# A change to a kernel

A Trainium2 kernel in raw Bass. Each change is traced through the code before it is run; then its result is given, and at the end why.

## The inputs

From the reference program:

~~~python
kernel_name = 'mk_decoder_postln_d2_seqx_r2_b5a53e'
~~~

The reference program's inputs, by name, type and shape:

~~~text
x: float32 [4, 1024, 512]
ctx_1024: float32 [4, 64, 512]
mask_Bx1xS2_if1: int32 [4, 1, 64]
L0_attn_Wq: float32 [512, 512]
L0_attn_Wk: float32 [512, 512]
L0_attn_Wv: float32 [512, 512]
L0_attn_Wo: float32 [512, 512]
L0_xattn_Wq: float32 [512, 512]
L0_xattn_bq: float32 [512]
L0_xattn_Wkv: float32 [512, 1024]
L0_xattn_bkv: float32 [1024]
L0_xattn_Wout: float32 [512, 512]
L0_xattn_bout: float32 [512]
L0_ffn_base_w: float32 [512, 512]
L0_ffn_base_b: float32 [512]
L0_ffn_lora_A: float32 [512, 8]
L0_ffn_lora_B: float32 [8, 8, 512]
L0_ffn_router_w: float32 [8, 512]
L0_ffn_router_b: float32 [8]
L1_attn_qkv_w: float32 [1536, 512]
L1_attn_qkv_b: float32 [1536]
L1_attn_proj_w: float32 [512, 512]
L1_attn_proj_b: float32 [512]
L1_ffn_w1: float32 [2048, 512]
L1_ffn_conv_w: float32 [2048, 1, 3]
L1_ffn_conv_b: float32 [2048]
L1_ffn_w2: float32 [512, 2048]
~~~

## The kernel

This version passes the check below. Parts that the changes do not touch are left out, as marked.

~~~python
from contextlib import ExitStack
import numpy as np
import concourse.bass as bass
from concourse import mybir
F32 = mybir.dt.float32
F32R = mybir.dt.float32r
BF16 = mybir.dt.bfloat16
F16 = mybir.dt.float16
F8 = mybir.dt.float8e4
I32 = mybir.dt.int32
ALU = mybir.AluOpType
ACT = mybir.ActivationFunctionType
AX = mybir.AxisListType
P = 128
B = 4
S = 1024
D = 512
H = 16
HD = D // H
C = D // P
G = P // HD
T = S // P
W = 2
WT = T // W
SK = 64
F = 2048
M = F // P
E8 = 8
SUB = 256
NSUB = S // SUB
DEPTH = 6
LAG = 3
LN_EPS = 1e-5
FLOW_EPS = 1e-6
NEG = -1e30
ROUND = 12582912.0
OFFSET = 1536.0
SCALE = float(HD) ** -0.5
LORA_SCALE = 2.0
STAGE_A, STAGE_B, STAGE_C, STAGE_D, STAGE_E, STAGE_F = range(6)
WEIGHTS = ["a_k", "a_q", "a_v", "a_o", "b_k", "b_v", "b_q", "b_o", "c_w", "d_q", "d_k", "d_v", "d_o"]
SLOTS = 4
AHEAD = 3
PER = {"a_maxed": 80, "a_recip": 8, "a_spread": 8, "attended": 32, "mixed_ready": 8, "b_attended": 8, "b_mixed": 8, "b_zeroed": 3,
# ... lines 45 to 51 left out
Q_SLOTS = 4
PROB_SLOTS = 8
TURN_SLOTS = 12
GROUPS = [[segs for segs in ([(2 * g, 0, 0), (2 * g, 2, P)], [(2 * g, 3, 0)], [(2 * g, 1, 0), (2 * g + 1, 1, 2 * P)],
                             [(2 * g + 1, 0, 0), (2 * g + 1, 2, P)], [(2 * g + 1, 3, 0)])] for g in range(C)]
GROUPS = [segs for of_g in GROUPS for segs in of_g]
ATTENDS = []
for _g in range(C):
    ATTENDS += [(5 * _g, 0), (5 * _g, 1), (5 * _g + 1, 0), (5 * _g + 2, 0), (5 * _g + 2, 1), (5 * _g + 3, 0), (5 * _g + 3, 1), (5 * _g + 4, 0)]
def attends_until(i):
    return max(ATTENDS.index((i, k)) for k in range(len(GROUPS[i]))) + 1
FIRST_PROJECTIONS = [("a_key", 0), ("a_query", 0), ("a_value", 0), ("a_key", 1), ("a_value", 1), ("a_query", 2),
                     ("a_value", 2), ("a_query", 1), ("a_value", 3), ("a_key", 2), ("a_query", 3), ("a_key", 3)]
HALVES = [(w, t, half) for w in range(W) for t in range(WT) for half in range(2)]
HALF_LAG = 2
HALF_SLOTS = 4
class Ring:
    def __init__(self, nc, now, banks, filled, freed):
        self.now, self.banks, self.filled, self.freed = now, banks, filled, freed
        self.names, self.taken = {}, 0
    def holds(self, name):
        return (self.now[0], name) in self.names
    def claim(self, pe, name):
        n = len(self.names)
        self.names[self.now[0], name] = n
        if n >= len(self.banks):
            pe.wait_ge(self.freed, n - len(self.banks) + 1)
        return self.banks[n % len(self.banks)]
    def drained(self, pe):
        if self.names:
            pe.wait_ge(self.freed, len(self.names))
    def take(self, eng, name):
        n = self.taken
        assert self.names[self.now[0], name] == n, (n, name)
        self.taken += 1
        eng.wait_ge(self.filled, n + 1)
        return self.banks[n % len(self.banks)]
    def peek(self, eng, name):
        n = self.names[self.now[0], name]
        eng.wait_ge(self.filled, n + 1)
        return self.banks[n % len(self.banks)]
    def bank(self, name):
        return self.banks[self.names[self.now[0], name] % len(self.banks)]
    def count(self, name):
        return self.names[self.now[0], name] + 1
def schedule(b):
    steps = [("a_begin",), ("weight", 3)]
# ... lines 99 to 155 left out
              ("d_spread", 0), ("d_total", 2), ("d_value", 2), ("d_turn", 3), ("d_spread", 1), ("d_total", 3), ("d_value", 3), ("d_turn", 4),
              ("d_value", 4), ("d_spread", 2), ("d_value", 5), ("d_turn", 5), ("d_value", 6), ("d_spread", 3), ("d_value", 7), ("d_turn", 6),
              ("d_turn", 7), ("d_sums2",), ("d_source", 0), ("d_source", 1), ("d_weigh", 0), ("d_weigh", 1), ("d_kv",)]
    steps += [("d_attend", 0, g) for g in range(C)] + [("d_out", 0, 0), ("d_out", 0, 1)]
    steps += [("d_attend", 1, g) for g in range(C)]
    steps += [("transpose", 4, t) for t in range(WT)] + [("e_score", 0)]
    steps += [("d_out", 1, 0), ("e_turn", 0), ("e_out", 0, 0), ("e_out", 0, 1), ("d_out", 1, 1)]
    if b < B - 1:
        steps += [("x_ahead",), ("weight_ahead", 0)]
    steps.append(("f_round", 0))
    steps += [("transpose", 4, t) for t in range(WT, T)]
    steps.append(("e_score", 1))
    if b < B - 1:
        steps += [("ahead", t) for t in range(WT)]
    steps += [("f_turn", 0, t) for t in range(WT)] + [("f_unit", 0)]
    at = {}
    for s in range(NSUB):
        last = s == NSUB - 1
        later = [(-4, ("f_absmax", s, 0)), (4, ("f_absmax", s, 1)), (6, ("f_abs", s)), (8, ("f_scale", s)),
                 (30, ("f_out", s, 0)), (31, ("f_out", s, 1)), (33, ("f_norm", s, 0)), (34, ("f_norm", s, 1))]
        later += [(8 if last else 8 + 2 * i, ("f_times", s, i)) for i in range(M // 2)]
        later += [(11 + 4 * k, ("f_quant", s, k)) for k in range(4)]
        later += [(16 + 4 * k + t, ("f_part", s, t, k)) for k in range(4) for t in range(2)]
        for offset, step in later:
            at.setdefault(M * (s + 1) + offset, []).append(step)
    for n, step in ((1, ("e_turn", 1)), (1, ("e_out", 1, 0)), (3, ("e_out", 1, 1)), (5, ("f_round", 1))):
        at.setdefault(n, []).append(step)
    if b < B - 1:
        for n, step in zip((1, 3, 5, 6, 10, 13, 19, 25, 31, 35, 41, 47), FIRST_PROJECTIONS):
            at.setdefault(n, []).append(("next", step))
        for t in range(WT, T):
            at.setdefault(3 + t, []).append(("ahead", t))
    for t in range(WT):
        at.setdefault(8 + t, []).append(("f_turn", 1, t))
    at.setdefault(8 + WT, []).append(("f_unit", 1))
    for n in range(NSUB * M):
        steps += [("f_begin",)] * (n == 0) + [("f_hidden", *divmod(n, M))] + at.pop(n, [])
    steps.append(("f_tail",))
    for n in sorted(at):
        steps += at[n]
    return [(b + 1, step[1]) if step[0] == "next" else (b, step) for step in steps]
def weight_rows(dram, i):
    return dram[WEIGHTS[i]].rearrange("(c p) n -> p c n", p=P)
def load_tokens(sp, x, sb, done):
    dst = sb["mixed"][:].rearrange("p w c n -> p (w c) n")
    for h in range(2):
        sp.dma_start(dst[:, WT * h:WT * h + WT, :], x.rearrange("(h t p) n -> h p t n", p=P, h=2)[h]).then_inc(done, 16)
def prologue(nc, ctx, dram, sb, banks, sems):
    def sem(name):
        return ctx.enter_context(nc.semaphore(name))
    loaded, ahead, turned, turn_taken, summed, rows, total, unit, cast, rounded, tern, colsum, zeroed = (sem(n) for n in (
        "constants_loaded", "first_loaded", "first_turned", "first_taken", "abs_summed", "abs_rows", "abs_total", "weight_unit", "constants_cast", "weights_rounded",
        "ternary_made", "column_sums", "zeroed"))
    chunk_loaded = [sem(f"ffn_chunk_loaded{n}") for n in range(2 * C)]
    w1f, w2f = sb["w1f"], sb["w2f"]
    with nc.Block() as block:
        @block.sync
        def _(sp):
            for c in range(C):
                sp.dma_start(w1f[:, c, :], dram["w1"].rearrange("(c p) n -> c p n", p=P)[c]).then_inc(chunk_loaded[c], 16)
            for c in range(C):
                sp.dma_start(w2f[:, 4 * c:4 * c + 4, :],
                             dram["w2"].rearrange("(c m p) n -> c p m n", p=P, m=4)[c]).then_inc(chunk_loaded[C + c], 16)
            for name, dst in (("c_ident", sb["ident"]), ("c_blocks", sb["blocks"]),
                              ("c_odd", sb["odd_rows"]), ("cw", sb["conv_w"]), ("cb", sb["conv_b"])):
                sp.dma_start(dst[:], dram[name]).then_inc(loaded, 16)
            sp.dma_start(sb["mask_f"][:], dram["c_masks"]).then_inc(loaded, 16)
            load_tokens(sp, dram["x"][0], sb, ahead)
            for i in range(AHEAD):
                sp.dma_start(sb["weights"][:, i], weight_rows(dram, i)).then_inc(sems[f"weight_loaded{i}"], 16)
        @block.gpsimd
        def _(pool):
            nc.gpsimd.memset(sb["ones"][:], 1.0).then_inc(zeroed, 1)
            nc.gpsimd.memset(sb["half_pow"][:], -0.5).then_inc(zeroed, 1)
            nc.gpsimd.memset(sb["ones16"][:], 1.0).then_inc(zeroed, 1)
            nc.gpsimd.memset(sb["row_ones"][:], 1.0).then_inc(zeroed, 1)
            nc.gpsimd.memset(sb["off16"][:], -OFFSET / P).then_inc(zeroed, 1)
            nc.gpsimd.memset(sb["ctx_rows"][:], 0.0).then_inc(zeroed, 1)
            nc.gpsimd.memset(sb["offset_col"][:], OFFSET).then_inc(zeroed, 1)
            nc.gpsimd.memset(sb["minus_round"][:], -ROUND).then_inc(zeroed, 1)
            nc.gpsimd.memset(sb["flow_eps"][:], FLOW_EPS).then_inc(zeroed, 1)
        @block.scalar
        def _(act):
            for i, w in enumerate((w1f, w2f)):
                src = w[:].rearrange("p a n -> p (a n)")
                for c in range(C):
                    act.wait_ge(chunk_loaded[i * C + c], 16)
                    if i + c:
                        act.wait_ge(summed, i * C + c)
                    nc.scalar.activation(sb["abs_scratch"][:], src[:, c * 2048:(c + 1) * 2048], ACT.Abs,
                                         accum_out=sb["abs_sum"][:, i * C + c:i * C + c + 1]).then_inc(summed, 1)
            act.wait_ge(loaded, 16 * 6)
            nc.scalar.copy(sb["ident16"][:], sb["ident"][:]).then_inc(cast, 1)
            nc.scalar.copy(sb["masks"][:], sb["mask_f"][:]).then_inc(cast, 1)
            for t in range(T):
                act.wait_ge(turned, t + 1)
                nc.scalar.copy(sb["xT"][:, :, P * t:P * t + P], banks[2 + t % 6].rearrange("p (c n) -> p c n", c=C))\
                    .then_inc(turn_taken, 1)
# ... lines 254 to 261 left out
        def _(dve):
# ... lines 263 to 281 left out
            dve.wait_ge(colsum, 1)
            nc.vector.tensor_copy(sb["col_sum"][:], banks[1]).then_inc(unit, 1)
        @block.tensor
        def _(pe):
            pe.wait_ge(zeroed, 9)
            for i in range(2):
                pe.wait_ge(rows, i + 1)
                nc.tensor.matmul(banks[0][:, 2 * i:2 * i + 1], sb["ones"][:], sb["abs_row"][:, i:i + 1],
                                 start=True, stop=True).then_inc(total, 1)
            pe.wait_ge(loaded, 16 * 6)
            pe.wait_ge(ahead, 16 * 2)
            for t in range(T):
                if t >= 6:
                    pe.wait_ge(turn_taken, t - 5)
                for c in range(C):
                    last = nc.tensor.transpose(banks[2 + t % 6][:, P * c:P * c + P],
# ... lines 298 to 304 left out
def sequence(nc, dram, sb, banks, sems):
    order = [step for b in range(B) for step in schedule(b)]
    q = sems
    now, feeding = [0], [False]
    act_ring = Ring(nc, now, banks[0:3], q["act_ring_filled"], q["act_ring_freed"])
    dve_ring = Ring(nc, now, banks[3:6], q["dve_ring_filled"], q["dve_ring_freed"])
    f_ring = Ring(nc, now, banks[0:1], q["f_ring_filled"], q["f_ring_freed"])
    first_taps = banks[1:3]
    a_ring = Ring(nc, now, [banks[i] for i in (0, 1, 2, 5, 7)], q["a_ring_filled"], q["a_ring_freed"])
    turn_ring = Ring(nc, now, banks[3:4], q["turn_ring_filled"], q["turn_ring_freed"])
    turn_act_ring = Ring(nc, now, banks[4:5], q["turn_act_ring_filled"], q["turn_act_ring_freed"])
    b_heads = (banks[6], banks[7])
    x, xT, ident, ones = sb["x"], sb["xT"], sb["ident"], sb["ones"]
# ... lines 318 to 325 left out
    def at(name, n):
        return now[0] * PER[name] + n
    def ring_of(name):
        for ring in (dve_ring, turn_ring, turn_act_ring, a_ring, f_ring):
            if ring.holds(name):
                return ring
        return act_ring
    def act_banks():
        return f_ring if feeding[0] else act_ring
    def taken(eng, name):
        ring = ring_of(name)
        eng.wait_ge(ring.freed, ring.count(name))
    def written(eng, name):
        ring = ring_of(name)
        eng.wait_ge(ring.filled, ring.count(name))
    def xT_ready(eng, stage, t):
        if stage > STAGE_A:
            taken(eng, ("transpose", stage, t))
        elif now[0] > 0:
            ring = f_ring if (now[0] - 1, ("ahead", t)) in f_ring.names else act_ring
            eng.wait_ge(ring.freed, ring.names[now[0] - 1, ("ahead", t)] + 1)
    def weight_ready(eng, name):
        i = WEIGHTS.index(name)
        slot = f"weight_loaded{i % SLOTS}"
        eng.wait_ge(q[slot], 16 * at(slot, i // SLOTS + 1))
    def turned_ring(j):
        return turn_act_ring if j % 2 else turn_ring
    def query(n):
        return sb["a_q"][:, n, :] if n < Q_SLOTS else sb["a_q_late"][:, n - Q_SLOTS, :]
    def query_ring(n):
        return act_banks() if n < Q_SLOTS else a_ring
    def a_turned(eng, i, j):
        if i >= TURN_SLOTS // G:
            eng.wait_ge(q["attended"], at("attended", attends_until(i - TURN_SLOTS // G)))
        return sb["turned"][:, (G * i + j) % TURN_SLOTS, 0:sum(P * (qc + 1) for _, qc, _ in GROUPS[i])]
    def counter(name, stage):
        late = stage >= STAGE_E
        return q[name + "_late" * late], T * (now[0] * (2 if late else 4) + stage - STAGE_E * late)
    def normed(eng, stage, tiles):
        done, before = counter("x_normed", stage)
        eng.wait_ge(done, before + tiles)
    def heads(c):
        return slice(c * P, (c + 1) * P)
    def tokens(w):
        return slice(w * D, (w + 1) * D)
    def half_tiles(h):
        return range(WT // 2 * h, WT // 2 * (h + 1))
    def half_window(w, h):
        return [WT * w + t for t in half_tiles(h)]
    def scale_hidden(engine, eng, s, i):
        taken(eng, ("f_scale", s))
        y = sb["f_y"][:, s % 2, 2 * i:2 * i + 2, :]
        if s == NSUB - 1 and i == 0:
            eng.wait_ge(q["f_scaled"], at("f_scaled", M // 2 * s))
        engine.tensor_tensor(y, y, sb["f_s2b"][:, None, :].broadcast_to([P, 2, SUB]), ALU.mult).then_inc(q["f_scaled"], 1)
    with nc.Block() as block:
        @block.tensor
        def _(pe):
            mm = nc.tensor.matmul
            def project(bank, weight, g, rhs, n):
                for c in range(C):
                    last = mm(bank[:, 0:n], weights[weight][:, c, heads(g)], rhs(c), start=(c == 0), stop=(c == C - 1))
                return last
            def rows(bank, lhsT, weight, stop=True):
                for c in range(C):
                    last = mm(bank, lhsT(c), weights[weight][:, c, :], start=(c == 0), stop=(stop and c == C - 1))
                return last
            def out_rows(stage, w, weight, tiles=range(WT)):
                weight_ready(pe, weight)
                for t in tiles:
                    bank = dve_ring.claim(pe, (f"{'abcdef'[stage]}_out", w * WT + t))
                    rows(bank, lambda c: sb["mixed"][:, w, c, heads(t)], weight).then_inc(dve_ring.filled, 1)
            def d_compact(bank, i, src, w):
                for g in range(C):
                    last = mm(bank[HD * g:HD * g + HD, :], sb["d_thin"][:, i, g, :], src[:, g, tokens(w)],
                              start=True, stop=True)
                last.then_inc(dve_ring.filled, 1)
            feeding[0] = False
            for now[0], step in order:
# ... lines 405 to 664 left out
                elif kind == "d_attend":
                    w, g = arg
                    mm(act_banks().claim(pe, ("d_sink", w, g)), sb["d_blk"][:, C + g, :], sb["d_qT"][:, g, tokens(w)],
                       start=True, stop=True).then_inc(act_banks().filled, 1)
                    taken(pe, ("d_kv", g))
                    mm(dve_ring.claim(pe, step), sb["d_blk"][:, g, :], sb["d_qn"][:, g, tokens(w)],
                       start=True, stop=True).then_inc(dve_ring.filled, 1)
                elif kind == "d_out":
                    w, h = arg
                    taken(pe, ("d_attend", w, C - 1))
                    out_rows(STAGE_D, w, "d_o", half_tiles(h))
                elif kind == "e_score":
                    w, = arg
                    xT_ready(pe, 4, WT * w + WT - 1)
                    bank = dve_ring.claim(pe, step)
                    for t in range(WT):
                        o = bank[:, SK * t:SK * t + SK]
                        first = w == 0 and t == 0
                        if first:
                            mm(o, sb["ident16"][:], mask_q[:, 0:SK], start=True, stop=False)
                        for c in range(C):
                            last = mm(o, xT[:, c, heads(WT * w + t)], sb["ctxT"][:, c, 0:SK],
                                      start=(c == 0 and not first), stop=(c == C - 1))
                    last.then_inc(dve_ring.filled, 1)
                elif kind == "e_turn":
                    w, = arg
                    pe.wait_ge(q["e_exp_ready"], at("e_exp_ready", w + 1))
                    bank = act_banks().claim(pe, step)
                    for t in range(WT):
                        last = nc.tensor.transpose(bank[:, heads(t)], sb["e_p"][:, w, t, :], ident[:])
                    last.then_inc(act_banks().filled, 1)
                elif kind == "e_out":
                    w, h = arg
                    taken(pe, ("e_turn", w))
                    for t in half_tiles(h):
                        mm(dve_ring.claim(pe, ("e_out", WT * w + t)), sb["e_pT"][:, heads(t)], sb["ctx_rows"][:],
                           start=True, stop=True).then_inc(dve_ring.filled, 1)
                elif kind == "f_turn":
                    w, t = arg
# ... lines 704 to 708 left out
                elif kind == "f_unit":
                    w, = arg
                    pe.wait_ge(q["f_diag_ready"], at("f_diag_ready", WT * (w + 1)))
                    mm(act_banks().claim(pe, step), ones[:], sb["f_diag"][:, w].rearrange("p a n -> p (a n)"),
                       start=True, stop=True).then_inc(act_banks().filled, 1)
                elif kind == "f_hidden":
                    s, m = arg
# ... lines 716 to 732 left out
                    pe.wait_ge(q["f_diag_ready"], at("f_diag_ready", WT * W + 2 * (s + 1)))
                    mm(act_banks().claim(pe, step)[:, 0:SUB], ones[:],
                       sb["f_diag"][:, s % W].rearrange("p a n -> p (a n)")[:, 0:SUB], start=True, stop=True)\
                        .then_inc(act_banks().filled, 1)
                elif kind == "f_part":
                    s, t, k = arg
                    bank = banks[6 + t]
                    if k == 0:
                        if s > 0:
                            pe.wait_ge(q["f_out_taken"], at("f_out_taken", 2 * s - 1 + t))
                        mm(bank, sb["off16"][:], sb["col_sum"][:], start=True, stop=False)
                    pe.wait_ge(q["f_hq_ready"], at("f_hq_ready", 4 * s + k + 1))
                    for m in range(4 * k, 4 * k + 4):
                        last = mm(bank, sb["f_hq"][:, s % 2, m, heads(t)], sb["w2"][:, m, :], start=False, stop=(m == M - 1))
                    if k == 3:
                        last.then_inc(q["f_out_filled"], 1)
        @block.scalar
        def _(act):
            run, copy = nc.scalar.activation, nc.scalar.copy
            def exponentials(i, heads_of):
                for j in heads_of:
                    slot = (G * i + j) % PROB_SLOTS
                    if i >= PROB_SLOTS // G:
                        written(act, ("a_turn", i - PROB_SLOTS // G, j))
                    bank = a_ring.take(act, ("a_score", i, j))
                    act.wait_ge(q["a_maxed"], at("a_maxed", G * i + j + 1))
                    for n, qc, o in GROUPS[i]:
                        keys = P * (qc + 1)
                        last = run(sb["prob"][:, slot, o:o + keys], bank[:, o:o + keys], ACT.Exp,
                                   bias=sb["neg_max"][:, n, qc, j:j + 1], accum_out=sb["a_sum"][:, n, qc, j:j + 1])
                    last.then_inc(a_ring.freed, 1)
            def silu(n):
                s, m = divmod(n, M)
                i = n % DEPTH
                act.wait_ge(q["f_conv_done"], at("f_conv_done", n + 2))
                if s >= 2 and m % 4 == 0:
                    act.wait_ge(q["f_hq_ready"], at("f_hq_ready", 4 * (s - 2) + m // 4 + 1))
                run(sb["f_y"][:, s % 2, m:m + 2, :], sb["f_a"][:, i:i + 2, :], ACT.Silu).then_inc(q["f_silu_done"], 1)
            feeding[0] = False
            for now[0], step in order:
# ... lines 773 to 858 left out
                elif kind == "d_turn":
                    t, = arg
                    copy(sb["mixed"][:, t // C, t % C, :], act_banks().take(act, step)).then_inc(act_banks().freed, 1)
                elif kind == "d_sums":
                    copy(sb["d_sel_r"][:], sb["d_sel"][:]).then_inc(q["d_halves_ready"], 1)
                elif kind == "d_total":
                    n, = arg
                    act.wait_ge(q["d_inverse_ready"], at("d_inverse_ready", n + 1))
                    if n >= 2:
                        written(act, ("d_spread", n - 2, C - 1))
                        act.wait_ge(q["d_halves_ready"], at("d_halves_ready", n))
                    run(sb["d_coarse"][:, n % 2, :], sb["d_inv"][:, n, :], ACT.Copy, scale=sb["odd_rows"][:]).then_inc(q["d_coarse_ready"], 1)
                elif kind == "d_source":
                    w, = arg
# ... lines 873 to 879 left out
                    if n >= 4:
                        taken(act, ("d_attend", 0, n - 4))
                    run(sb["d_inv"][:, n % 4, :], bank, ACT.Sigmoid, bias=sb["d_sink_const"][:, g:g + 1])\
                        .then_inc(act_banks().freed, 1)
                elif kind == "e_score":
                    w, = arg
                    taken(act, ("e_score", w))
                    if w == 0:
                        act.wait_ge(q["e_pad"], at("e_pad", 1))
                    run(sb["e_p"][:, w, :, 0:SK], sb["e_s"][:], ACT.Exp, scale=float(D) ** -0.5)\
                        .then_inc(q["e_exp_ready"], 1)
                elif kind == "e_turn":
                    w, = arg
                    copy(sb["e_pT"][:], act_banks().take(act, step)).then_inc(act_banks().freed, 1)
                elif kind == "f_turn":
                    w, t = arg
                    bank = act_banks().take(act, step).bitcast(BF16)
                    o = 1 + P * (WT * w + t)
                    copy(sb["f_xqT"][:, :, o:o + P], bank[:, 0:D].rearrange("p (c n) -> p c n", c=C)).then_inc(act_banks().freed, 1)
                elif kind == "f_unit":
                    w, = arg
                    copy(sb["f_unit"][:, 1 + D * w:1 + D * w + D], act_banks().take(act, step)).then_inc(act_banks().freed, 1)
                elif kind == "f_hidden":
                    s, m = arg
                    n = M * s + m
                    taken(act, step)
                    if n >= DEPTH:
                        act.wait_ge(q["f_silu_done"], at("f_silu_done", (n - DEPTH) // 2 + 1))
                    i = n % DEPTH
                    g = sb["f_g"][:, i, :]
# ... lines 910 to 913 left out
                    run(sb["f_z"][:, i, :], g[:, 1:SUB + 1], ACT.Identity, scale=sb["conv_w"][:, m, 1:2],
                        bias=sb["conv_b"][:, m:m + 1]).then_inc(q["f_tap_done"], 1)
                    if n >= LAG and n % 2 == 1:
                        silu(n - LAG)
                elif kind == "f_tail":
                    silu(NSUB * M - 2)
                elif kind == "f_scale":
                    copy(sb["f_s2b"][:], act_banks().take(act, step)[:, 0:SUB]).then_inc(act_banks().freed, 1)
                elif kind == "f_quant":
                    s, k = arg
# ... lines 924 to 929 left out
        def _(dve):
            v = nc.vector
            done = [0]
            def link(ins):
                done[0] += 1
                ins.then_inc(q["dve_step"], 1)
                dve.wait_ge(q["dve_step"], done[0])
            def step_of(ins):
                done[0] += 1
                ins.then_inc(q["dve_step"], 1)
                return done[0]
            def add_and_stats(stage, t, residual):
                if stage == STAGE_F:
                    dve.wait_ge(q["f_out_filled"], at("f_out_filled", t + 1))
                    residual(t, banks[6 + t % 2]).then_inc(q["f_out_taken"], 1)
                    dve.wait_ge(q["f_out_taken"], at("f_out_taken", t + 1))
                else:
                    bank = dve_ring.take(dve, (f"{'abcdef'[stage]}_out", t))
                    residual(t, bank).then_inc(dve_ring.freed, 1)
                    dve.wait_ge(dve_ring.freed, dve_ring.taken)
                link(v.bn_stats(sb["bn"][:, t, :], x[:, t, :]))
                v.bn_aggr(sb["stats"][:, t, :], sb["bn"][:, t, :]).then_inc(counter("stats_ready", stage)[0], 1)
            def normalise(stage, t):
                ready, before = counter("rstd_ready", stage)
                dve.wait_ge(ready, 2 * (before + t + 1))
                v.tensor_scalar(x[:, t, :], x[:, t, :], sb["stats"][:, t, 0:1], sb["rstd"][:, t:t + 1],
                                ALU.subtract, ALU.mult).then_inc(counter("x_normed", stage)[0], 1)
            def layer_norm(stage, tiles, residual):
                for i, t in enumerate(tiles):
                    add_and_stats(stage, t, residual)
                    if i:
                        normalise(stage, tiles[i - 1])
                normalise(stage, tiles[-1])
            def norm_tile(stage, t):
                add_and_stats(stage, t, add_rows(stage))
                if t > 0:
                    normalise(stage, t - 1)
                if t == T - 1:
                    normalise(stage, t)
            def add_rows(stage):
                def residual(t, bank):
                    if stage == STAGE_A:
                        dve.wait_ge(q[f"x_loaded{t // WT}"], 16 * (now[0] + 1))
                    if stage in (STAGE_B, STAGE_C, STAGE_D):
                        dve.wait_ge(q["bias_added"], at("bias_added", (stage - 1) * T + t + 1))
                    return v.tensor_tensor(x[:, t, :], bank, x[:, t, :], ALU.add)
                return residual
            def window(w):
                return range(WT * w, WT * w + WT)
            def eps_weights(sums, out, blocks):
                link(v.scalar_tensor_tensor(sb["d_tot"][:], sums[:, 0, :], FLOW_EPS, sums[:, 1, :], ALU.add, ALU.add))
                v.tensor_tensor(out, blocks, sb["d_tot"][:, :, None].broadcast_to([P, *out.shape[1:]]), ALU.mult)\
                    .then_inc(q["d_weights_ready"], 1)
            blocks = sb["blocks"][:, None, :].broadcast_to([P, C, P])
            thin_blocks = sb["blocks"][:].rearrange("p (r k) -> p r k", k=4)[:, None, :, 0].broadcast_to([P, C, HD])
            def maxima(i):
                for j in range(G):
                    bank = a_ring.peek(dve, ("a_score", i, j))
                    for n, qc, o in GROUPS[i]:
                        last = v.tensor_reduce(sb["neg_max"][:, n, qc, j:j + 1], bank[:, o:o + P * (qc + 1)],
                                               AX.X, ALU.max, negate=True)
                    last.then_inc(q["a_maxed"], 1)
            def last_tap(n):
                m, i = n % M, n % DEPTH
                dve.wait_ge(q["f_tap_done"], at("f_tap_done", 2 * n + 1))
                v.scalar_tensor_tensor(sb["f_a"][:, i, :], sb["f_g"][:, i, 2:SUB + 2], sb["conv_w"][:, m, 2:3],
                                       first_taps[n % 2][:, 0:SUB], ALU.mult, ALU.add)\
                    .then_inc(q["f_tap2_done"], 1)
            for now[0], step in order:
# ... lines 999 to 1161 left out
                elif kind == "d_weigh":
                    w, = arg
                    bank = dve_ring.take(dve, step)
                    for t in range(WT):
                        vt = sb["d_v"][:, WT * w + t, :].rearrange("p (h n) -> p h n", h=H)
                        e = bank[:, heads(t)].rearrange("p (h k) -> p h k", h=H)[:, :, 0:1].broadcast_to([P, H, HD])
                        last = v.tensor_tensor(vt, vt, e, ALU.mult)
                        last.then_inc(dve_ring.freed if t == WT - 1 else q["d_v_weighed"], 1)
                elif kind == "d_kv":
                    bank = dve_ring.take(dve, ("d_esum",))[:, 0:2 * C].rearrange("p (g w) -> p g w", w=W)
# ... lines 1172 to 1175 left out
                    for g in range(C):
                        bank = dve_ring.take(dve, ("d_kv", g))
                        v.scalar_tensor_tensor(sb["d_blk"][:, g, :], bank[:, 0:P], sb["d_fac"][:, g:g + 1],
                                               sb["blocks"][:], ALU.mult, ALU.mult).then_inc(dve_ring.freed, 1)
                elif kind == "d_attend":
                    w, g = arg
                    bank = dve_ring.take(dve, step)
                    taken(dve, ("d_sink", w, g))
                    v.tensor_tensor(sb["mixed"][:, w, g, :], bank, sb["d_inv"][:, g, :], ALU.mult)\
                        .then_inc(dve_ring.freed, 1)
                elif kind == "d_out":
                    layer_norm(STAGE_D, half_window(*arg), add_rows(STAGE_D))
                elif kind == "e_score":
                    w, = arg
                    bank = dve_ring.take(dve, step)[:, 0:SK * WT].rearrange("p (t k) -> p t k", t=WT)
                    if w == 1:
                        dve.wait_ge(q["e_exp_ready"], at("e_exp_ready", 1))
                    link(v.tensor_reduce(sb["e_mx"][:], bank, AX.X, ALU.max))
                    v.tensor_tensor(sb["e_s"][:], bank, sb["e_mx"][:, :, None].broadcast_to([P, WT, SK]), ALU.subtract)\
# ... lines 1195 to 1217 left out
                elif kind == "f_hidden":
# ... lines 1219 to 1224 left out
                    if n >= DEPTH:
                        dve.wait_ge(q["f_tap_done"], at("f_tap_done", 2 * (n - DEPTH + 1)))
                        dve.wait_ge(q["f_tap2_done"], at("f_tap2_done", n - DEPTH + 1))
                    v.tensor_tensor(sb["f_g"][:, n % DEPTH, :], bank[:, 0:SUB + 2],
# ... lines 1229 to 1272 left out
            def rstd(stage, tiles):
                stats, before = counter("stats_ready", stage)
                ready, _ = counter("rstd_ready", stage)
                for t in tiles:
                    n = before + t
                    pool.wait_ge(stats, n + 1)
                    g_.tensor_scalar(sb["var"][:, t:t + 1], sb["stats"][:, t, 1:2], LN_EPS, None, ALU.add).then_inc(ready, 1)
                    pool.wait_ge(ready, 2 * n + 1)
                    g_.tensor_tensor(sb["rstd"][:, t:t + 1], sb["var"][:, t:t + 1], sb["half_pow"][:], ALU.pow)\
                        .then_inc(ready, 1)
            def add_first_tap(n):
                pool.wait_ge(q["f_tap_done"], at("f_tap_done", 2 * n + 2))
                pool.wait_ge(q["f_tap2_done"], at("f_tap2_done", n + 1))
                a = sb["f_a"][:, n % DEPTH, :]
                g_.tensor_tensor(a, a, sb["f_z"][:, n % DEPTH, :], ALU.add).then_inc(q["f_conv_done"], 1)
# ... lines 1288 to 1368 left out
            def load(dst, src, done):
                sp.dma_start(dst, src).then_inc(q[done], 16)
# ... lines 1371 to 1423 left out
def place(nc):
    sb = {}
    at = [nc.sbuf_base + (-nc.sbuf_base) % 32]
    size = {F32: 4, F32R: 4, I32: 4, BF16: 2, F16: 2, F8: 1}
    def put(name, shape, dtype=F32):
        n = int(np.prod(shape)) * size[dtype]
        sb[name] = nc.alloc_sbuf_tensor_at(name, [P, *shape], dtype, offset=at[0])
        at[0] += n + (-n) % 32
# ... lines 1432 to 1436 left out
    put("row_ones", [P], BF16)
    put("ones", [P])
    put("ones16", [P], F16)
    put("off16", [P], F16)
    put("blocks", [P])
    put("odd_rows", [1])
    put("col_sum", [D], F16)
    put("conv_w", [M, 3])
    put("conv_b", [M])
    for name, shape in (("abs_sum", [2 * C]), ("abs_row", [2]), ("unit", [2]), ("unit_inv", [2]), ("unit127", [2]),
                        ("half_pow", [1]), ("offset_col", [1]), ("minus_round", [1]), ("flow_eps", [2])):
        put(name, shape)
    put("x", [T, D])
# ... lines 1450 to 1454 left out
    for name, shape, dtype in (
            ("neg_max", [W * C, WT, G], F32), ("a_sum", [W * C, WT, G], F32), ("a_rcp", [2, WT * G], F32), ("bn", [T, 6], F32), ("stats", [T, 2], F32), ("var", [T], F32), ("rstd", [T], F32),
            ("b_bias", [2 * C], F32), ("b_mask_all", [SK], I32), ("b_seen", [SK], F32), ("b_any", [1], F32), ("b_max", [2, E8], F32), ("b_sum", [C, WT, G], F32), ("b_rcp", [C * WT * G], F32),
            ("c_rl", [C, HD], F32), ("c_sum", [WT, 16], F32), ("c_rb", [E8], F32), ("c_lg", [WT, E8], F32), ("c_mid", [WT, E8], F32), ("c_e", [WT, E8], F32),
            ("c_gate16", [WT, E8], BF16), ("c_red", [WT], F32), ("c_mx", [WT], F32),
            ("d_bias", [2 * C], F32), ("d_sum", [2, W, C], F32), ("d_sum2", [2, W, C], F32), ("d_tot", [C], F32),
# ... lines 1461 to 1466 left out
    room = at[0]
# ... lines 1468 to 1472 left out
    at[0] = room + 68 * 1024
    room2 = at[0]
    put("prob", [PROB_SLOTS, D])
    put("a_spread", [D])
    at[0] += 16 * 1024 + 2176
    end = at[0]
    for name, shape in (("e_p", [W, WT, P]), ("e_pT", [D]), ("e_s", [WT, SK])):
        put(name, shape)
    assert at[0] <= nc.sbuf_usable_end, (at[0], nc.sbuf_usable_end)
    def again(start, limit, *entries):
        at[0] = start
        for entry in entries:
            put(*entry)
        assert at[0] <= limit, (entries[0][0], at[0] - limit)
# ... lines 1487 to 1490 left out
    again(room, room2, ("c_gmT", [W, D]), ("c_parts", [W, D]))
    again(room, room2, ("d_kT", [C, S]), ("d_qT", [C, S]), ("d_v", [T, D]), ("d_qn", [C, S]), ("d_bias_v", [D]),
          ("d_bias_o", [D]))
    again(room2, end, ("d_inv", [4, D]), ("d_sel", [C, P]), ("d_blk", [2 * C, P]), ("d_thin", [3, C, HD]),
          ("d_sel_r", [C, P], F32R), ("d_coarse", [2, D], F32R), ("d_halves", [2, D], F32R))
    again(weights + AHEAD * C * D * 4, room, ("f_unit", [S + 2]), ("f_s2b", [SUB]), ("f_tmp", [D]))
    again(room + 24 * 1024, end, ("f_g", [DEPTH, SUB + 2]), ("f_a", [DEPTH, SUB]), ("f_z", [DEPTH, SUB]), ("f_y", [2, M, SUB]),
          ("f_am", [2, SUB]), ("f_diag", [W, WT, P]), ("f_xqT", [C, S + 2], BF16), ("f_hq", [2, M, SUB], F16))
    again(at[0] - M * SUB * 2, end, ("f_xq", [T, D], BF16))
    again(room, end, ("w1f", [C, F]), ("w2f", [M, D]), ("mask_f", [P]))
    again(weights + AHEAD * C * D * 4, room, ("abs_scratch", [F]))
    return sb
SEMAPHORES = (
    "act_ring_filled", "act_ring_freed", "f_ring_filled", "f_ring_freed", "dve_ring_filled", "dve_ring_freed",
    "ahead_loaded", "x_loaded0", "x_loaded1", "ctx_loaded", "weight_loaded0", "weight_loaded1", "weight_loaded2", "weight_loaded3",
    "b_loaded", "c_loaded", "d_loaded", "a_ring_filled", "a_ring_freed", "turn_ring_filled", "turn_ring_freed",
# ... lines 1507 to 1512 left out
def program(nc, dram):
    with ExitStack() as ctx:
        psum = ctx.enter_context(nc.psum_tensor("psum", [P, 8, D], F32))
        banks = [psum[:, i, :] for i in range(8)]
        sb = place(nc)
        sems = {name: ctx.enter_context(nc.semaphore(name)) for name in SEMAPHORES}
        prologue(nc, ctx, dram, sb, banks, sems)
        sequence(nc, dram, sb, banks, sems)
def constants():
    ident = np.eye(P, dtype=np.float32)
    blocks = np.kron(np.eye(G), np.ones((HD, HD))).astype(np.float32)
    sel_d = np.zeros((P, C, P), np.float32)
    for g in range(C):
        for j in range(G):
            sel_d[HD * g + E8 * j:HD * g + E8 * j + 2, g, HD * j:HD * j + HD] = 1.0
    odd = (np.arange(P) % 2).astype(np.float32).reshape(P, 1)
    masks = np.triu(np.full((P, P), NEG), 1).astype(np.float32)
    return {"c_ident": ident, "c_odd": odd, "c_blocks": blocks, "c_sel_d": sel_d, "c_masks": masks}
def layout(inputs):
    a = {k: np.asarray(v) for k, v in inputs.items()}
    qkv, qkv_b = a["L1_attn_qkv_w"], a["L1_attn_qkv_b"]
    wkv, bkv = a["L0_xattn_Wkv"], a["L0_xattn_bkv"]
    column = lambda v: v.reshape(-1, P).T
    out = {
        "x": a["x"], "ctx": a["ctx_1024"], "ctxT": a["ctx_1024"].transpose(0, 2, 1),
        "mask_row": np.tile(a["mask_Bx1xS2_if1"], (1, 1, 8)),
        "a_q": a["L0_attn_Wq"].T, "a_k": a["L0_attn_Wk"].T, "a_v": a["L0_attn_Wv"].T, "a_o": a["L0_attn_Wo"].T,
        "b_q": a["L0_xattn_Wq"], "b_k": wkv[:, :D], "b_v": wkv[:, D:], "b_o": a["L0_xattn_Wout"],
        "b_bias": np.concatenate([column(a["L0_xattn_bq"]), column(bkv[:D])], 1), "b_bv": bkv[None, D:],
        "b_bo": a["L0_xattn_bout"][None],
        "c_w": a["L0_ffn_base_w"].T, "c_router": a["L0_ffn_router_w"].T, "c_lora_a": a["L0_ffn_lora_A"],
        "c_lora_b": a["L0_ffn_lora_B"].reshape(64, D), "c_rb": a["L0_ffn_router_b"][None], "c_bo": a["L0_ffn_base_b"][None],
        "d_q": qkv[:D].T, "d_k": qkv[D:2 * D].T, "d_v": qkv[2 * D:].T, "d_o": a["L1_attn_proj_w"].T,
        "d_bias": np.concatenate([column(qkv_b[:D]), column(qkv_b[D:2 * D])], 1), "d_bv": qkv_b[None, 2 * D:],
        "d_bo": a["L1_attn_proj_b"][None],
        "w1": a["L1_ffn_w1"].T, "w2": a["L1_ffn_w2"].T,
        "cw": a["L1_ffn_conv_w"].reshape(M, P, 3).transpose(1, 0, 2), "cb": column(a["L1_ffn_conv_b"]),
    }
    out.update(constants())
    return {k: np.ascontiguousarray(v) for k, v in out.items()}
def kernel(**inputs):
    import concourse.bacc as bacc
    from concourse.bass_utils import run_bass_kernel_spmd
    nc = bacc.Bacc("TRN2", target_bir_lowering=False, num_devices=1, dynamic_dma_scratch_size=1024)
    arrays = layout(inputs)
    dram = {name: nc.dram_tensor(f"in_{name}", a.shape, mybir.dt.from_np(a.dtype), kind="ExternalInput").ap()
            for name, a in arrays.items()}
    dram["out"] = nc.dram_tensor("out", (B, S, D), F32, kind="ExternalOutput").ap()
    program(nc, dram)
    result = run_bass_kernel_spmd(nc, [{f"in_{name}": a for name, a in arrays.items()}], core_ids=[0])
    return result.results[0]["out"]
~~~

## The check

Each version is built for the chip and then run in the instruction-level simulator with its race detector on. The run must end, and the outputs must be finite and agree with the reference within bounds. A version can fail by a data race, a semaphore race, a deadlock, NaN or inf, wrong values, a read of memory that it has not written, or a refusal by the build. The simulator fills memory that was never written with NaN and refuses most reads of bytes that still belong to an earlier tile.

## Change 1, to the kernel above

~~~diff
--- before.py
+++ after.py
@@ -159,35 +159,35 @@
     steps += [("d_attend", 0, g) for g in range(C)] + [("d_out", 0, 0), ("d_out", 0, 1)]
     steps += [("d_attend", 1, g) for g in range(C)]
     steps += [("transpose", 4, t) for t in range(WT)] + [("e_score", 0)]
-    steps += [("d_out", 1, 0), ("e_turn", 0), ("e_out", 0, 0), ("e_out", 0, 1), ("d_out", 1, 1)]
+    steps += [("d_out", 1, 0), ("e_gather", 0), ("d_out", 1, 1), ("e_turn", 0), ("e_out", 0, 0), ("e_out", 0, 1)]
     if b < B - 1:
         steps += [("x_ahead",), ("weight_ahead", 0)]
     steps.append(("f_round", 0))
     steps += [("transpose", 4, t) for t in range(WT, T)]
-    steps.append(("e_score", 1))
-    if b < B - 1:
-        steps += [("ahead", t) for t in range(WT)]
+    ahead = [("ahead", t) for t in range(WT) if b < B - 1]
+    steps += [("e_score", 1)] + ahead[:2] + [("e_gather", 1)] + ahead[2:]
     steps += [("f_turn", 0, t) for t in range(WT)] + [("f_unit", 0)]
     at = {}
     for s in range(NSUB):
         last = s == NSUB - 1
-        later = [(-4, ("f_absmax", s, 0)), (4, ("f_absmax", s, 1)), (6, ("f_abs", s)), (8, ("f_scale", s)),
-                 (30, ("f_out", s, 0)), (31, ("f_out", s, 1)), (33, ("f_norm", s, 0)), (34, ("f_norm", s, 1))]
+        later = [(-4, ("f_absmax", s, 0)), (4, ("f_absmax", s, 1)), (5, ("f_abs", s)), (7, ("f_scale", s))]
         later += [(8 if last else 8 + 2 * i, ("f_times", s, i)) for i in range(M // 2)]
         later += [(11 + 4 * k, ("f_quant", s, k)) for k in range(4)]
-        later += [(16 + 4 * k + t, ("f_part", s, t, k)) for k in range(4) for t in range(2)]
+        later += [(15 + 4 * k, ("f_part", s, 0, k)) for k in range(4)]
+        later += [((16 + 4 * k, 30 + k)[not last], ("f_part", s, 1, k)) for k in range(4)]
+        later += [(29, ("f_out", s, 0)), (33, ("f_out", s, 1)), (32, ("f_norm", s, 0)), (35, ("f_norm", s, 1))]
         for offset, step in later:
             at.setdefault(M * (s + 1) + offset, []).append(step)
     for n, step in ((1, ("e_turn", 1)), (1, ("e_out", 1, 0)), (3, ("e_out", 1, 1)), (5, ("f_round", 1))):
         at.setdefault(n, []).append(step)
-    if b < B - 1:
-        for n, step in zip((1, 3, 5, 6, 10, 13, 19, 25, 31, 35, 41, 47), FIRST_PROJECTIONS):
-            at.setdefault(n, []).append(("next", step))
-        for t in range(WT, T):
-            at.setdefault(3 + t, []).append(("ahead", t))
     for t in range(WT):
         at.setdefault(8 + t, []).append(("f_turn", 1, t))
     at.setdefault(8 + WT, []).append(("f_unit", 1))
+    if b < B - 1:
+        for t in range(WT, T):
+            at.setdefault(4 + t, []).append(("ahead", t))
+        for n, step in zip((1, 3, 5, 6, 14, 21, 30, 37, 46, 53, 62, 69), FIRST_PROJECTIONS):
+            at.setdefault(n, []).insert(0, ("next", step))
     for n in range(NSUB * M):
         steps += [("f_begin",)] * (n == 0) + [("f_hidden", *divmod(n, M))] + at.pop(n, [])
     steps.append(("f_tail",))
@@ -217,7 +217,7 @@
                 sp.dma_start(w2f[:, 4 * c:4 * c + 4, :],
                              dram["w2"].rearrange("(c m p) n -> c p m n", p=P, m=4)[c]).then_inc(chunk_loaded[C + c], 16)
             for name, dst in (("c_ident", sb["ident"]), ("c_blocks", sb["blocks"]),
-                              ("c_odd", sb["odd_rows"]), ("cw", sb["conv_w"]), ("cb", sb["conv_b"])):
+                              ("c_odd", sb["odd_rows"]), ("c_stacked", sb["stacked"]), ("cw", sb["conv_w"]), ("cb", sb["conv_b"])):
                 sp.dma_start(dst[:], dram[name]).then_inc(loaded, 16)
             sp.dma_start(sb["mask_f"][:], dram["c_masks"]).then_inc(loaded, 16)
             load_tokens(sp, dram["x"][0], sb, ahead)
@@ -244,7 +244,7 @@
                         act.wait_ge(summed, i * C + c)
                     nc.scalar.activation(sb["abs_scratch"][:], src[:, c * 2048:(c + 1) * 2048], ACT.Abs,
                                          accum_out=sb["abs_sum"][:, i * C + c:i * C + c + 1]).then_inc(summed, 1)
-            act.wait_ge(loaded, 16 * 6)
+            act.wait_ge(loaded, 16 * 7)
             nc.scalar.copy(sb["ident16"][:], sb["ident"][:]).then_inc(cast, 1)
             nc.scalar.copy(sb["masks"][:], sb["mask_f"][:]).then_inc(cast, 1)
             for t in range(T):
@@ -288,7 +288,7 @@
                 pe.wait_ge(rows, i + 1)
                 nc.tensor.matmul(banks[0][:, 2 * i:2 * i + 1], sb["ones"][:], sb["abs_row"][:, i:i + 1],
                                  start=True, stop=True).then_inc(total, 1)
-            pe.wait_ge(loaded, 16 * 6)
+            pe.wait_ge(loaded, 16 * 7)
             pe.wait_ge(ahead, 16 * 2)
             for t in range(T):
                 if t >= 6:
@@ -308,7 +308,7 @@
     now, feeding = [0], [False]
     act_ring = Ring(nc, now, banks[0:3], q["act_ring_filled"], q["act_ring_freed"])
     dve_ring = Ring(nc, now, banks[3:6], q["dve_ring_filled"], q["dve_ring_freed"])
-    f_ring = Ring(nc, now, banks[0:1], q["f_ring_filled"], q["f_ring_freed"])
+    f_ring = Ring(nc, now, [banks[0], banks[7]], q["f_ring_filled"], q["f_ring_freed"])
     first_taps = banks[1:3]
     a_ring = Ring(nc, now, [banks[i] for i in (0, 1, 2, 5, 7)], q["a_ring_filled"], q["a_ring_freed"])
     turn_ring = Ring(nc, now, banks[3:4], q["turn_ring_filled"], q["turn_ring_freed"])
@@ -330,6 +330,8 @@
             if ring.holds(name):
                 return ring
         return act_ring
+    def f_out_bank(t):
+        return banks[7 if t == T - 1 else 6]
     def act_banks():
         return f_ring if feeding[0] else act_ring
     def taken(eng, name):
@@ -676,15 +678,22 @@
                 elif kind == "e_score":
                     w, = arg
                     xT_ready(pe, 4, WT * w + WT - 1)
+                    bank = act_banks().claim(pe, step)
+                    for c in range(C // 2):
+                        for half in range(2):
+                            last = mm(bank[SK * half:SK * half + SK, :], sb["ctxT"][:, C // 2 * half + c, 0:SK],
+                                      xT[:, C // 2 * half + c, tokens(w)], start=(c == 0), stop=(c == C // 2 - 1))
+                    last.then_inc(act_banks().filled, 1)
+                elif kind == "e_gather":
+                    w, = arg
+                    taken(pe, ("e_score", w))
                     bank = dve_ring.claim(pe, step)
                     for t in range(WT):
                         o = bank[:, SK * t:SK * t + SK]
                         first = w == 0 and t == 0
                         if first:
                             mm(o, sb["ident16"][:], mask_q[:, 0:SK], start=True, stop=False)
-                        for c in range(C):
-                            last = mm(o, xT[:, c, heads(WT * w + t)], sb["ctxT"][:, c, 0:SK],
-                                      start=(c == 0 and not first), stop=(c == C - 1))
+                        last = mm(o, sb["e_parts"][:, w, heads(t)], sb["stacked"][:], start=not first, stop=True)
                     last.then_inc(dve_ring.filled, 1)
                 elif kind == "e_turn":
                     w, = arg
@@ -736,10 +745,12 @@
                         .then_inc(act_banks().filled, 1)
                 elif kind == "f_part":
                     s, t, k = arg
-                    bank = banks[6 + t]
+                    bank = f_out_bank(2 * s + t)
                     if k == 0:
-                        if s > 0:
-                            pe.wait_ge(q["f_out_taken"], at("f_out_taken", 2 * s - 1 + t))
+                        if 2 * s + t == T - 1:
+                            f_ring.drained(pe)
+                        elif s + t > 0:
+                            pe.wait_ge(q["f_out_taken"], at("f_out_taken", 2 * s + t))
                         mm(bank, sb["off16"][:], sb["col_sum"][:], start=True, stop=False)
                     pe.wait_ge(q["f_hq_ready"], at("f_hq_ready", 4 * s + k + 1))
                     for m in range(4 * k, 4 * k + 4):
@@ -883,7 +894,10 @@
                         .then_inc(act_banks().freed, 1)
                 elif kind == "e_score":
                     w, = arg
-                    taken(act, ("e_score", w))
+                    copy(sb["e_parts"][:, w, :], act_banks().take(act, step)).then_inc(act_banks().freed, 1)
+                elif kind == "e_gather":
+                    w, = arg
+                    taken(act, ("e_gather", w))
                     if w == 0:
                         act.wait_ge(q["e_pad"], at("e_pad", 1))
                     run(sb["e_p"][:, w, :, 0:SK], sb["e_s"][:], ACT.Exp, scale=float(D) ** -0.5)\
@@ -941,7 +955,7 @@
             def add_and_stats(stage, t, residual):
                 if stage == STAGE_F:
                     dve.wait_ge(q["f_out_filled"], at("f_out_filled", t + 1))
-                    residual(t, banks[6 + t % 2]).then_inc(q["f_out_taken"], 1)
+                    residual(t, f_out_bank(t)).then_inc(q["f_out_taken"], 1)
                     dve.wait_ge(q["f_out_taken"], at("f_out_taken", t + 1))
                 else:
                     bank = dve_ring.take(dve, (f"{'abcdef'[stage]}_out", t))
@@ -1185,7 +1199,7 @@
                         .then_inc(dve_ring.freed, 1)
                 elif kind == "d_out":
                     layer_norm(STAGE_D, half_window(*arg), add_rows(STAGE_D))
-                elif kind == "e_score":
+                elif kind == "e_gather":
                     w, = arg
                     bank = dve_ring.take(dve, step)[:, 0:SK * WT].rearrange("p (t k) -> p t k", t=WT)
                     if w == 1:
@@ -1440,6 +1454,7 @@
     put("off16", [P], F16)
     put("blocks", [P])
     put("odd_rows", [1])
+    put("stacked", [SK])
     put("col_sum", [D], F16)
     put("conv_w", [M, 3])
     put("conv_b", [M])
@@ -1476,7 +1491,7 @@
     put("a_spread", [D])
     at[0] += 16 * 1024 + 2176
     end = at[0]
-    for name, shape in (("e_p", [W, WT, P]), ("e_pT", [D]), ("e_s", [WT, SK])):
+    for name, shape in (("e_p", [W, WT, P]), ("e_s", [WT, SK])):
         put(name, shape)
     assert at[0] <= nc.sbuf_usable_end, (at[0], nc.sbuf_usable_end)
     def again(start, limit, *entries):
@@ -1494,9 +1509,12 @@
     again(room2, end, ("d_inv", [4, D]), ("d_sel", [C, P]), ("d_blk", [2 * C, P]), ("d_thin", [3, C, HD]),
           ("d_sel_r", [C, P], F32R), ("d_coarse", [2, D], F32R), ("d_halves", [2, D], F32R))
     again(weights + AHEAD * C * D * 4, room, ("f_unit", [S + 2]), ("f_s2b", [SUB]), ("f_tmp", [D]))
-    again(room + 24 * 1024, end, ("f_g", [DEPTH, SUB + 2]), ("f_a", [DEPTH, SUB]), ("f_z", [DEPTH, SUB]), ("f_y", [2, M, SUB]),
+    again(room + 24 * 1024, end, ("f_g", [DEPTH, SUB + 2]), ("f_a", [DEPTH, SUB]), ("f_z", [DEPTH, SUB]))
+    second_y = at[0] + M * SUB * 4
+    again(at[0], end, ("f_y", [2, M, SUB]),
           ("f_am", [2, SUB]), ("f_diag", [W, WT, P]), ("f_xqT", [C, S + 2], BF16), ("f_hq", [2, M, SUB], F16))
     again(at[0] - M * SUB * 2, end, ("f_xq", [T, D], BF16))
+    again(second_y, end, ("e_parts", [W, D]), ("e_pT", [D]))
     again(room, end, ("w1f", [C, F]), ("w2f", [M, D]), ("mask_f", [P]))
     again(weights + AHEAD * C * D * 4, room, ("abs_scratch", [F]))
     return sb
@@ -1527,7 +1545,7 @@
             sel_d[HD * g + E8 * j:HD * g + E8 * j + 2, g, HD * j:HD * j + HD] = 1.0
     odd = (np.arange(P) % 2).astype(np.float32).reshape(P, 1)
     masks = np.triu(np.full((P, P), NEG), 1).astype(np.float32)
-    return {"c_ident": ident, "c_odd": odd, "c_blocks": blocks, "c_sel_d": sel_d, "c_masks": masks}
+    return {"c_ident": ident, "c_stacked": np.tile(np.eye(SK, dtype=np.float32), (2, 1)), "c_odd": odd, "c_blocks": blocks, "c_sel_d": sel_d, "c_masks": masks}
 def layout(inputs):
     a = {k: np.asarray(v) for k, v in inputs.items()}
     qkv, qkv_b = a["L1_attn_qkv_w"], a["L1_attn_qkv_b"]
~~~

### Trace

1. Inventory, in diff order.
   - Schedule tail: `e_score` is split into `e_score` and `e_gather`, and the order of `d_out`, `e_turn` and `e_out` changes. `f_abs` and `f_scale` move one trip earlier. `f_part`, `f_out` and `f_norm` get new offsets. "next" and "ahead" steps move.
   - Prologue: `c_stacked` is loaded, and the count goes from `16 * 6` to `16 * 7` on ACT and PE.
   - `f_ring` gets banks 0 and 7. `f_out_bank` gives bank 7 for tile T-1 and bank 6 otherwise.
   - PE: `e_score` becomes partial products in an act bank; the new `e_gather` uses a dve bank; `f_part` has new waits on `f_out_taken` and `f_ring.drained`.
   - ACT: copies into `e_parts`. DVE: `e_gather` replaces `e_score`, and the bank of `add_and_stats` changes.
   - `place`: `stacked` is added (256 bytes); `e_pT` moves to `second_y` and `e_parts` is put there. `constants` adds `c_stacked`.

2. Prologue count. Six names now run through the loop (`c_ident`, `c_blocks`, `c_odd`, `c_stacked`, `cw`, `cb`) and the mask makes seven DMAs of 16, so `16 * 7` is the full sum. `np.tile(eye(64), (2, 1))` is [128, 64], which matches `put("stacked", [SK])`. PE waits for `loaded` before its transposes, so `stacked` is in place by `e_gather`. This holds.

3. `e_score` arithmetic. For half 0, c = 0 and 1 write rows 0..63; for half 1, c = 2 and 3 write rows 64..127, over 512 token columns, which is one bank. The loop has c outside and half inside, so two accumulation groups are open at once in one bank. Does the second `start=True` clear the first group's bits? The Trainium skill's PSUM page puts the cleared zone at bank × written quadrants. Rows 0..63 are quadrants 0 and 1, and rows 64..127 are quadrants 2 and 3, so the groups are independent. `e_gather` then multiplies `e_parts[:, w, heads(t)]` (128 × 128, transposed) by `stacked`, summing rows k and k + 64: [128, 64] at columns 64t. The mask matmul for w = 0, t = 0 opens that group and its single product closes it before t = 1 starts. The values come out right.

4. `e_score` ordering. PE claims from `act_banks()`; `feeding` is still false, since `f_begin` comes later. ACT takes, copies to `e_parts` and frees. PE's `taken(pe, ("e_score", w))` waits for that free, so the read of `e_parts` is ordered. ACT's exponential waits `taken(act, ("e_gather", w))`, the DVE free of the `e_s` subtraction. The `link` and take order follow PE's claim order: `d_out(1,0)`, `e_gather(0)`, `d_out(1,1)`, `e_out`. No cycle here.

5. `e_parts` and `e_pT` placement. `f_g` takes 6208 bytes, `f_a` and `f_z` 6144 each, so `second_y` = room + 24576 + 18496 + 16384 = room + 59456. `e_parts` ends at 63552 and `e_pT` at 65600. The region from 49152 to 65536 is `d_qn`; the next 64 bytes are the head of `d_bias_v`. Could ACT overwrite `d_qn` while `d_attend` still reads it? ACT's copy waits for `e_score` to be filled, and matmuls complete in order on PE, after `d_attend`. At the other end, the second half of `f_y` is first written for s = 1, at about n = 19, behind `taken(act, step)` on an `f_hidden` that PE issues after `e_out(1,1)` at n = 3. The only unseen part is the last readers of `d_bias_v`, which belong to stage D's value rows. Space falls at the end (2048 out, 256 in).

6. `f_part` offsets, with M = F // P = 16 and NSUB = 4. `((16 + 4 * k, 30 + k)[not last]`: for s < 3, `not last` is True, index 1, so offset 30 + k. For s = 3 it is 16 + 4k. Keys are M*(s + 1) + offset:
   - s = 0, t = 0: 31, 35, 39, 43. `f_out(0,0)` at 45.
   - s = 0, t = 1: 46, 47, 48, 49. `f_out(0,1)` at 49.
   - s = 1, t = 0: 32 + 15 = 47, then 51, 55, 59.
   So `f_part(1,0,0)` falls at 47, before `f_part(0,1,2)` at 48 and `f_part(0,1,3)` at 49. Within key 47, s = 0's entry `f_part(0,1,1)` was appended first.

7. Are those tiles on one bank? `f_out_bank(2 * s + t)` gives bank 6 for tiles 0..6, so tiles 1 and 2 share bank 6 while their steps interleave. What stops `f_part(1,0,0)` from restarting the bank? `pe.wait_ge(q["f_out_taken"], at("f_out_taken", 2 * s + t))`, here 2 above the batch base.

8. Who brings `f_out_taken` to 2? The printed increment is `residual(t, f_out_bank(t)).then_inc(q["f_out_taken"], 1)`, one per tile. The old wait `2 * s - 1 + t`, which named the tile two earlier on an alternating bank, agrees with one increment per tile. Tile 0 gives 1. Tile 1's residual is preceded by `dve.wait_ge(q["f_out_filled"], at("f_out_filled", t + 1))`, which is 2. `f_out_filled` rises only in `if k == 3`, so the second rise comes from `f_part(0,1,3)`, key 49 on PE.

9. PE's queue then runs in batch 0: key 46 `f_part(0,1,0)` waits for `f_out_taken` ≥ 1, met by tile 0, whose last part is at 43. Key 47: `f_part(0,1,1)` runs, then `f_part(1,0,0)` waits for ≥ 2. DVE waits for `f_out_filled` ≥ 2. That increment sits in PE's own stream two keys behind the wait. PE traces `for now[0], step in order`, and `order` is the plain concatenation of `schedule(b)`, so nothing moves key 49 ahead. Could an unseen DVE or Pool line also raise `f_out_taken`? The old passing wait would then have let PE overwrite an unread tile, and `add_and_stats` waits for exactly `t + 1` itself, so one per tile stands.

10. Remaining places. For s = 3, tile 7 goes to bank 7 at 80, 84, 88 and 92; `f_ring.drained(pe)` at 80 follows the last f claims (`f_scale` at 71, the projections up to 69), so it could be met. Tile 6 at 79 would wait for 6 and meet the same pattern with tile 5 at 78..81. Bank 7 in `f_ring` against `a_ring`'s bank 7 rests partly on left-out lines. The new `insert(0, ...)` of "next" steps alters claim order equally for PE and ACT.

11. Weighing. The attention split in stage E holds in values, order and placement. The certain fault is the self-wait on PE at key 47 of the first batch: `f_part(1,0,0)` needs tile 1 to be drained, and tile 1's last matmuls lie behind it in the same queue. No timing avoids it. The bank 7 questions are only possible. The forecast is a hang.

Verdict before the run: it deadlocks (chance of passing: 4 in 100).

### Result

The version deadlocked.

~~~text
DeadlockException: Deadlock detected!
simulate(): machine quiescent with 42 timeline(s) still parked — deadlock:
  core 0 I-14822: parked on SemWait { wait: SyncWait { sync_type: semaphore, id: 105, ant_name: Some("dve_ring_freed"), wait_mode: sem_ge_imm, wait_value: Some(159), wait_reg: None }, receive_overhead_ns: 4 }
  core 0 I-20307: parked on SemWait { wait: SyncWait { sync_type: semaphore, id: 104, ant_name: Some("dve_ring_filled"), wait_mode: sem_ge_imm, wait_value: Some(159), wait_reg: None }, receive_overhead_ns: 11 }
  core 0 I-26160: parked on SemWait { wait: SyncWait { sync_type: semaphore, id: 162, ant_name: Some("f_tap2_done"), wait_mode: sem_ge_imm, wait_value: Some(48), wait_reg: None }, receive_overhead_ns: 35 }
  core 0 I-28009: parked on SemWait { wait: SyncWait { sync_type: semaphore, id: 133, ant_name: Some("x_normed_late"), wait_mode: sem_ge_imm, wait_value: Some(10), wait_reg: None }, receive_overhead_ns: 0 }
  core 0 I-3519: parked on SemWait { wait: SyncWait { sync_type: semaphore, id: 169, ant_name: Some("f_out_taken"), wait_mode: sem_ge_imm, wait_value: Some(2), wait_reg: None }, receive_overhead_ns: 29 }
[cut]
~~~

## Trying a fix

Steps 6 to 9 found it: PE's `f_out_taken` wait for 2 is `f_part(1,0,0)` at key 47, ahead of `f_part(0,1,3)` at 49. Pool's `f_tap2_done` 48 is n = 47, so `f_out(0,1)` at 49 is also beyond reach; for s = 2 and 3 too, PE's wait stands ahead of the earlier tile's last part.

~~~diff
--- before.py
+++ after.py
@@ -174,5 +174,5 @@
         later += [(8 if last else 8 + 2 * i, ("f_times", s, i)) for i in range(M // 2)]
         later += [(11 + 4 * k, ("f_quant", s, k)) for k in range(4)]
-        later += [(15 + 4 * k, ("f_part", s, 0, k)) for k in range(4)]
+        later += [(18 + 3 * k, ("f_part", s, 0, k)) for k in range(4)]
         later += [((16 + 4 * k, 30 + k)[not last], ("f_part", s, 1, k)) for k in range(4)]
         later += [(29, ("f_out", s, 0)), (33, ("f_out", s, 1)), (32, ("f_norm", s, 0)), (35, ("f_norm", s, 1))]
~~~

Tile 0's parts move to offsets 18, 21, 24, 27, so the next subsequence starts at 34, after the second tile's parts at 30..33 and its `f_out` at 33. `f_out` at 29 still precedes 30, and every `f_quant` (11, 15, 19, 23) precedes its part. Tile 6 runs at 82..91, after tile 5 at 78..81, and fills before tile 7. The hidden risk is bank 7 in `f_ring` and left-out waits; a pass is likely. Chance of passing: 80 in 100.

The patched version passed the check.

The run confirms that starting the next subsequence's first tile at offset 34 ends the hang, in the simulator and not on a chip. The patch cures the fault: `f_part(1,0,0)` moves to key 50, behind `f_part(0,1,3)` and `f_out(0,1)` at 49. It gives up some of the spread of a first tile's matmuls among the hidden trips. That DVE could not reach `f_out(0,1)` rests partly on left-out lines.

## Why change 1 failed

The rule comes from the code: an engine's waits stand in program order, so a wait hangs if the increment it needs depends on that engine's own later instructions. Before change 1, tiles alternated between banks 6 and 7: tile 2 shared bank 6 with tile 0, and its wait at 48 needed only tile 0's drain, at key 46. By the code, a chip would hang too.

The trace in hindsight. One sentence of step 9 is inexact: "DVE waits for `f_out_filled` ≥ 2". With `f_out(0,1)` at key 49, DVE had likely not reached that wait: it was likely held earlier, at its work for `f_hidden` 48, which PE issues only after the wait at 47. This fits the parked `dve_ring_filled`. Step 9 thus missed a second reason for the hang, but its fault on PE stands.

Steps 6 to 9 decided it: the keys, the shared bank 6, and a value that only a later PE instruction can bring about. Step 5 rested on left-out lines for the last readers of `d_bias_v`, and step 10 for `a_ring`'s use of bank 7. The patched version keeps `e_parts`, `e_pT` and bank 7 in `f_ring` as they were, and its pass shows no fault from either in the simulator. Step 10's later instance, tile 6 at 79 against tile 5 at 78 to 81, was never reached in the failing run; the patched version starts tile 6 at 82.

To carry over. When a schedule change makes two successive accumulation tiles share one PSUM bank, compute every step's position and check that the earlier tile's last matmul precedes, on the same engine, the wait that needs that tile drained, and that the drain does not stand behind work which that engine issues only after the wait.
